# Offset convolution on one row-shifted map copy, third-row taps split over the two partition halves

A Trainium2 kernel in raw Bass, reviewed for correctness before it was run.

## The reference

~~~python
import numpy as np
import jax
import jax.numpy as jnp
def _softmax(x, axis=-1):
    return jax.nn.softmax(x, axis=axis)
def _gelu(x):
    return jax.nn.gelu(x, approximate=True)
def _silu(x):
    return jax.nn.silu(x)
def _sigmoid(x):
    return jax.nn.sigmoid(x)
def _layernorm(x, axis=-1, eps=1e-05):
    m = jnp.mean(x, axis=axis, keepdims=True)
    v = jnp.var(x, axis=axis, keepdims=True)
    return (x - m) / jnp.sqrt(v + eps)
def _scatter_add(tgt, idx, src, axis=0):
    return tgt.at[idx].add(src)
def _segment_sum(src, seg, n):
    return jax.ops.segment_sum(src, seg, n)
kernel_name = 'mk_conv_preact_d2_conv_nchw256_r4_b4fd0d'
def setup_inputs(seed: int=0):
    np.random.seed(seed)
    _w = jnp.asarray
    def _rec_inputs():
        import jax
        import jax.numpy as jnp
        _gk = jax.random.key(seed)
        x = -0.0003482 + 1 * jax.random.normal(jax.random.fold_in(_gk, 1), (8, 64, 24, 24), jnp.float32)
        return x
    x = _rec_inputs()
    def _L0_conv_setup():
        import jax, jax.numpy as jnp
        import numpy as np
        B, C, H, W, P_OUT = (8, 64, 24, 24, 64)
        EPS = 1e-05
        def _bilinear_sample(maps, coords):
            N, Hm, Wm = maps.shape
            cy = jnp.clip(coords[..., 0], 0.0, Hm - 1)
            cx = jnp.clip(coords[..., 1], 0.0, Wm - 1)
            y0 = jnp.floor(cy)
            x0 = jnp.floor(cx)
            y0i = y0.astype(jnp.int32)
            x0i = x0.astype(jnp.int32)
            y1i = jnp.minimum(y0i + 1, Hm - 1)
            x1i = jnp.minimum(x0i + 1, Wm - 1)
            dy = cy - y0
            dx = cx - x0
            flat = maps.reshape(N, Hm * Wm)
            def g(yi, xi):
                return jnp.take_along_axis(flat, yi * Wm + xi, axis=1)
            v00 = g(y0i, x0i)
            v01 = g(y0i, x1i)
            v10 = g(y1i, x0i)
            v11 = g(y1i, x1i)
            top = v00 + (v01 - v00) * dx
            bot = v10 + (v11 - v10) * dx
            return top + (bot - top) * dy
        key = jax.random.key(seed)
        k0, k1, k2 = jax.random.split(key, 3)
        x = jax.random.normal(k0, (B, C, H, W), jnp.float32)
        w_off = jax.random.normal(k1, (2 * C, C, 3, 3), jnp.float32) * 0.01
        gamma = jnp.ones((C,), jnp.float32)
        beta = jnp.zeros((C,), jnp.float32)
        w_pw = jax.random.normal(k2, (P_OUT, C), jnp.float32) * (1.0 / np.sqrt(C))
        return {'x': x, 'w_off': w_off, 'gamma': gamma, 'beta': beta, 'w_pw': w_pw}
    _L0_conv_all = _L0_conv_setup()
    _L0_conv_in = {k: v for k, v in _L0_conv_all.items() if k in ('w_off', 'gamma', 'beta', 'w_pw')}
    del _L0_conv_all
    def _L1_conv_setup():
        import jax, jax.numpy as jnp
        import numpy as np
        ITER_N = 5
        def covpool(x):
            M = x.shape[-1]
            xc = x - x.mean(axis=-1, keepdims=True)
            return jnp.einsum('bcm,bdm->bcd', xc, xc) / M
        def sqrtm_ns(A, iter_n=ITER_N):
            C = A.shape[-1]
            I = jnp.eye(C, dtype=A.dtype)
            normA = jnp.trace(A, axis1=-2, axis2=-1)[:, None, None]
            Y = A / normA
            Z = jnp.broadcast_to(I, A.shape)
            for i in range(iter_n):
                T = 0.5 * (3.0 * I - Z @ Y)
                Y_new = Y @ T
                if i < iter_n - 1:
                    Z = T @ Z
                Y = Y_new
            return Y * jnp.sqrt(normA)
        key = jax.random.key(seed)
        k1, k2, k3 = jax.random.split(key, 3)
        B, C, H, W = (32, 64, 16, 16)
        r = 8
        x = jax.random.normal(k1, (B, C, H, W), dtype=jnp.float32)
        w1 = jax.random.normal(k2, (C // r, C), dtype=jnp.float32) * 0.05
        b1 = jnp.zeros((C // r,), dtype=jnp.float32)
        w2 = jax.random.normal(k3, (C, C // r), dtype=jnp.float32) * 0.05
        b2 = jnp.zeros((C,), dtype=jnp.float32)
        return {'x': x, 'w1': w1, 'b1': b1, 'w2': w2, 'b2': b2}
    _L1_conv_all = _L1_conv_setup()
    _L1_conv_in = {k: v for k, v in _L1_conv_all.items() if k in ('w1', 'b1', 'w2', 'b2')}
    del _L1_conv_all
    return {'x': x, 'L0_conv_w_off': _L0_conv_in['w_off'], 'L0_conv_gamma': _L0_conv_in['gamma'], 'L0_conv_beta': _L0_conv_in['beta'], 'L0_conv_w_pw': _L0_conv_in['w_pw'], 'L1_conv_w1': _L1_conv_in['w1'], 'L1_conv_b1': _L1_conv_in['b1'], 'L1_conv_w2': _L1_conv_in['w2'], 'L1_conv_b2': _L1_conv_in['b2']}
def reference(x, L0_conv_w_off, L0_conv_gamma, L0_conv_beta, L0_conv_w_pw, L1_conv_w1, L1_conv_b1, L1_conv_w2, L1_conv_b2):
    import jax
    import jax.numpy as jnp
    def _L0_conv_ref(x, w_off, gamma, beta, w_pw):
        import jax, jax.numpy as jnp
        import numpy as np
        B, C, H, W, P_OUT = (8, 64, 24, 24, 64)
        EPS = 1e-05
        def _bilinear_sample(maps, coords):
            N, Hm, Wm = maps.shape
            cy = jnp.clip(coords[..., 0], 0.0, Hm - 1)
            cx = jnp.clip(coords[..., 1], 0.0, Wm - 1)
            y0 = jnp.floor(cy)
            x0 = jnp.floor(cx)
            y0i = y0.astype(jnp.int32)
            x0i = x0.astype(jnp.int32)
            y1i = jnp.minimum(y0i + 1, Hm - 1)
            x1i = jnp.minimum(x0i + 1, Wm - 1)
            dy = cy - y0
            dx = cx - x0
            flat = maps.reshape(N, Hm * Wm)
            def g(yi, xi):
                return jnp.take_along_axis(flat, yi * Wm + xi, axis=1)
            v00 = g(y0i, x0i)
            v01 = g(y0i, x1i)
            v10 = g(y1i, x0i)
            v11 = g(y1i, x1i)
            top = v00 + (v01 - v00) * dx
            bot = v10 + (v11 - v10) * dx
            return top + (bot - top) * dy
        b, c, h, w = x.shape
        xp = jnp.pad(x, ((0, 0), (0, 0), (1, 1), (1, 1)))
        hp, wp = (h + 2, w + 2)
        offsets = jax.lax.conv_general_dilated(xp, w_off, window_strides=(1, 1), padding=((1, 1), (1, 1)), dimension_numbers=('NCHW', 'OIHW', 'NCHW'))
        off = offsets.reshape(b * c, hp * wp, 2)
        gy, gx = jnp.meshgrid(jnp.arange(hp, dtype=jnp.float32), jnp.arange(wp, dtype=jnp.float32), indexing='ij')
        grid = jnp.stack([gy.ravel(), gx.ravel()], axis=-1)
        coords = off + grid[None]
        sampled = _bilinear_sample(xp.reshape(b * c, hp, wp), coords)
        xd = sampled.reshape(b, c, hp, wp)[:, :, 1:-1, 1:-1]
        mean = jnp.mean(xd, axis=(0, 2, 3), keepdims=True)
        var = jnp.var(xd, axis=(0, 2, 3), keepdims=True)
        xn = (xd - mean) * jax.lax.rsqrt(var + EPS)
        xn = xn * gamma[None, :, None, None] + beta[None, :, None, None]
        xr = jax.nn.relu(xn)
        return jnp.einsum('bchw,oc->bohw', xr, w_pw)
    def _L1_conv_ref(x, w1, b1, w2, b2):
        import jax, jax.numpy as jnp
        import numpy as np
        ITER_N = 5
        def covpool(x):
            M = x.shape[-1]
            xc = x - x.mean(axis=-1, keepdims=True)
            return jnp.einsum('bcm,bdm->bcd', xc, xc) / M
        def sqrtm_ns(A, iter_n=ITER_N):
            C = A.shape[-1]
            I = jnp.eye(C, dtype=A.dtype)
            normA = jnp.trace(A, axis1=-2, axis2=-1)[:, None, None]
            Y = A / normA
            Z = jnp.broadcast_to(I, A.shape)
            for i in range(iter_n):
                T = 0.5 * (3.0 * I - Z @ Y)
                Y_new = Y @ T
                if i < iter_n - 1:
                    Z = T @ Z
                Y = Y_new
            return Y * jnp.sqrt(normA)
        B, C, h, w = x.shape
        xf = x.reshape(B, C, h * w)
        cov = covpool(xf)
        cov_sqrt = sqrtm_ns(cov, ITER_N)
        v = cov_sqrt.mean(axis=1)
        hdn = jax.nn.relu(jnp.einsum('oc,bc->bo', w1, v) + b1)
        a = jax.nn.sigmoid(jnp.einsum('oc,bc->bo', w2, hdn) + b2)
        return a[:, :, None, None] * x
    def _gn(v, G=32, eps=1e-05):
        B_, C_, H_, W_ = v.shape
        g = v.reshape(B_, G, C_ // G, H_, W_)
        m = jnp.mean(g, axis=(2, 3, 4), keepdims=True)
        s = jnp.var(g, axis=(2, 3, 4), keepdims=True)
        return ((g - m) / jnp.sqrt(s + eps)).reshape(v.shape)
    def _ln_c(v, eps=1e-06):
        m = jnp.mean(v, axis=1, keepdims=True)
        s = jnp.var(v, axis=1, keepdims=True)
        return (v - m) / jnp.sqrt(s + eps)
    def _ln_t(v, eps=1e-05):
        m = jnp.mean(v, axis=-1, keepdims=True)
        s = jnp.var(v, axis=-1, keepdims=True)
        return (v - m) / jnp.sqrt(s + eps)
    def _to_tokens(v):
        B_, C_, H_, W_ = v.shape
        return v.reshape(B_, C_, H_ * W_).transpose(0, 2, 1)
    def _from_tokens(t, like):
        B_, C_, H_, W_ = like.shape
        return t.transpose(0, 2, 1).reshape(B_, C_, H_, W_)
    x = x + _L0_conv_ref(_gn(x), L0_conv_w_off, L0_conv_gamma, L0_conv_beta, L0_conv_w_pw)
    x = x + _L1_conv_ref(_gn(x), L1_conv_w1, L1_conv_b1, L1_conv_w2, L1_conv_b2)
    return x
_drawn_inputs = setup_inputs
def setup_inputs(seed=0):
    import zlib
    import numpy as np
    out = dict(_drawn_inputs(seed))
    spreads = {'L0_conv_gamma': (1.0, 0.2),
     'L0_conv_beta': (0.0, 0.1),
     'L1_conv_b1': (0.0, 0.8),
     'L1_conv_b2': (0.0, 0.533)}
    factors = {'L1_conv_w1': 58.38, 'L1_conv_w2': 8.0}
    for name, (base, spread) in spreads.items():
        noise = np.random.default_rng([zlib.crc32(name.encode()), seed]).standard_normal(out[name].shape)
        drawn = base * np.exp(spread * noise) if base else spread * noise
        out[name] = jnp.asarray(drawn.astype(out[name].dtype))
    for name, factor in factors.items():
        out[name] = (out[name] * factor).astype(out[name].dtype)
    return out
~~~

## The kernel before

This version passed the check below.

Parts that the change does not touch are left out, as marked.

~~~python
import concourse.bass as bass
from concourse import mybir
from contextlib import ExitStack
def deform_conv_then_covariance_attention(nc, x, w_off, gamma, beta, w_pw, w1, b1, w2, b2, out):
    f32 = mybir.dt.float32
    i32 = mybir.dt.int32
    u32 = mybir.dt.uint32
    ALU = mybir.AluOpType
    ACT = mybir.ActivationFunctionType
    AXX = mybir.AxisListType.X
    MAX = bass.bass_isa.ReduceOp.max
    P = 128
    B, C, H, W = x.shape
    HID = w1.shape[0]
    T = B // 2
    PIX = H * W
    HH = H // 2
    Q = HH * W
    GR = W + 4
    GN = GR * GR
    GW = GR * (GR + 1)
    MR, MC = HH + 2, W + 2
    PAIRS = HH + 1
    PC = 2 * W
    CA = (PAIRS + 1) // 2
    BANK = 512
    F0 = BANK - CA * PC
    TP = Q // 3
    MAGIC = 1.5 * 2.0 ** 23
    ITERS = 5
    G2 = B // 2
    OUT_GROUPS = ((0, 3), (3, B))
    OUT_SPLIT = 5
    EPS = 1e-5
    ONE_BITS = 0x3F800000
    x_pair = x.rearrange("(t par) c h w -> (par c) t (h w)", par=2)
    x_half = x.rearrange("b c (hh r) w -> hh c b (r w)", hh=2)
    out_half = out.rearrange("b c (hh r) w -> hh c b (r w)", hh=2)
    w_off_rows = w_off.rearrange("(c par) i kh kw -> par c (i kh kw)", par=2)
    ctx = ExitStack()
    with ctx:
        def sb(name, shape, dt=f32):
            return ctx.enter_context(nc.sbuf_tensor(name, shape, dt))
        def sem(name):
            return ctx.enter_context(nc.semaphore(name))
        xp_ = sb("x_pairs", [P, T, PIX])
        xh = sb("x_halves", [P, B, Q])
        gmap = sb("gmap", [P, B, GW])
        gcol = sb("gmap_columns", [P, 2, GW])
        hmap = sb("hmap", [P, B, MR, MC])
        wn = sb("w_off_natural", [P, C * 9])
        wt = sb("w_off_taps", [P, 6, P])
        wpn = sb("w_pw_natural", [P, P])
        wpt = sb("w_pw_blocks", [P, P])
        w1n = sb("w1_natural", [HID, 2, C])
        w1t = sb("w1_t", [P, HID])
        w2n = sb("w2_natural", [P, HID])
        w2t = sb("w2_t", [HID, P])
        gb = sb("gamma_beta", [P, 2])
        b1s = sb("b1_col", [HID, 1])
        b2s = sb("b2_col", [P, 1])
        ident = sb("ident", [P, P])
        lane = sb("lane", [P, 2, 32])
        lanet = sb("lane_of_partition", [P, 2, 32])
        halves = sb("one_half", [P, 32])
        pairm = sb("mean_of_group_pair", [P, P])
        halfm = sb("mean_of_halves", [P, P])
        halfd = sb("deviation_from_halves", [P, P])
        quadm = sb("mean_of_group_halves", [P, P])
        quadd = sb("deviation_from_group_halves", [P, P])
        ones = sb("ones", [P, P])
        id64 = sb("ident_per_image", [P, C])
        id15 = sb("ident_times_1_5", [P, C])
        eps = sb("eps", [P, 1])
        neg1 = sb("minus_one", [P, 1])
        iotaq = sb("position", [P, B, Q])
        iotag = sb("map_coordinate", [P, GR])
        f_row0 = sb("offset_row_base", [P, 1])
        chan = sb("channel", [P, 1])
# ... lines 80 to 106 left out
        slo = sb("slot_offset", [P, 2])
        slm = sb("slot_map", [P, GR, GR])
        tent = sb("slot_tents", [P, 2, GR])
        tentb = sb("slot_tents_falling", [P, 2, GR])
        slrow = sb("slot_rows", [P, GR])
        slval = sb("slot_value", [P, 1])
        st2 = sb("bn_stats", [P, B, 6])
# ... lines 114 to 130 left out
        YZ = sb("ns_y_z", [P, T, 2, C])
# ... lines 132 to 142 left out
        gmap_d = nc.dram_tensor("gmap_scratch", [B * C, GN], f32).ap()
        off_d = nc.dram_tensor("offset_scratch", [P * B * Q, 2], f32).ap()
        off_dv = off_d.rearrange("(p b q) k -> p b (q k)", p=P, b=B)
        ps = ctx.enter_context(nc.psum_tensor("ps", [P, 8, BANK], f32))
        psf = ps[:, 0:4, :].rearrange("p (u k) n -> p u (k n)", u=2)
        pstat = ps[:, 4, :]
        NS_HALF = ((0, T // 2), (T // 2, T))
        P_BANK, YZ_BANK = (0, 3), (1, 2)
        X1_BANK = (0, 1, 2, 3, 5, 6, 7, 0)
        X1_ACT = (0, 4, 5, 6)
        COV_BANK = (7, 3)
        pcov = [ps[:, bank, 0:T // 2 * P].rearrange("p (t c) -> p t c", c=P) for bank in COV_BANK]
        var3 = pstat[:, 128:128 + B]
        stat3 = pstat[:, 64:64 + 6 * B].rearrange("p (m b k) -> p m b k", m=3, b=B)
        x_in = [sem(f"x_tile_in_{t}") for t in range(T)]
        xh_in = sem("x_halves_in")
        w_in = sem("w_off_in")
        small_in = sem("small_inputs_in")
        wpn_zero = sem("w_pw_zeroed")
        pool_steps = sem("pool_steps")
        dve_steps = sem("dve_steps")
        act_steps = sem("act_steps")
        consts = sem("constants_ready")
        positions_ok = sem("positions_ready")
        maps_zero = sem("maps_zeroed")
        mats = sem("averaging_matrices_ready")
        wtrans = sem("weights_transposed")
        wready = sem("weights_ready")
        gn1_mv = sem("gn1_mean_var_ready")
        gn1_ps = sem("gn1_group_in_psum")
        gn1_v = sem("gn1_var_ready")
        gn1_sd = sem("gn1_std_ready")
        gn1_ok = sem("gn1_scale_ready")
        gm_ok = sem("conv_map_ready")
        maps_in = [sem(f"map_copies_in_{k}") for k in range(2)]
        hm_ok = sem("half_map_ready")
        conv_ok = sem("offsets_in_psum")
        off_ok = sem("offsets_in_sbuf")
        dx_ok = sem("x_differences_ready")
        left_ok = sem("left_differences_ready")
        abs_ok = sem("abs_offsets_ready")
        image_done = sem("buffers_free_for_image")
        gmap_saved = sem("gmap_in_dram")
        off_saved = sem("offsets_in_dram")
        along = sem("steps_along_rows")
        across = sem("steps_across_rows")
        dve_held = sem("dve_held")
        pool_held = sem("pool_held")
        loop_steps = sem("far_loop_steps")
        late_steps = sem("dve_late_steps")
        slot_put = sem("slot_values_put")
        after_steps = sem("after_rounds_steps")
        excess_ok = sem("offset_excess_ready")
        count_ok = sem("far_count_ready")
        most_ok = sem("far_count_max_ready")
        rounds_ok = sem("rounds_ready")
        rows_ok = sem("gather_rows_ready")
        slot_map_in = sem("slot_map_in")
        slot_off_in = sem("slot_offset_in")
        bn_mv = sem("bn_mean_var_ready")
        bn_ps = sem("bn_channel_in_psum")
        bn_v = sem("bn_var_ready")
# ... lines 205 to 238 left out
        class Steps:
            def __init__(self, eng, s, base=0, carrier=None):
                self.eng, self.s, self.base, self.n, self.carrier = eng, s, base, 0, carrier
            def then(self, ins):
                self.n = self.n + 1
                ins.then_inc(self.s, 1)
            def wait(self):
                self.eng.wait_ge(self.s, self.base + self.n)
                if self.carrier is not None:
                    self.eng.sem_inc(self.carrier, 1)
            def link(self, ins):
                self.then(ins)
                self.wait()
        def interior(b, p0, r0, c0):
            return gmap[p0:p0 + C, b, 0:GN].rearrange("p (r k) -> p r k", k=GR)[:, r0:r0 + H, c0:c0 + W]
        def conv_window(image_map, first, pairs):
            win = image_map[:, first:first + 2 * GR * pairs].rearrange("p (m k) -> p m k", k=2 * GR)
            return win[:, :, 0:2 * (GR - 2)].rearrange("p m (a k) -> p m a k", a=2)[:, :, :, 0:W]
        def windows(ap, n, step):
            return bass.AP(ap.tensor, ap.offset, [list(ap.ap[0]), [step, n]] + [list(d) for d in ap.ap[1:]])
        def rows(ap):
            return ap.rearrange("p (r k) -> p r k", k=W)
        def rows3(ap):
            return ap.rearrange("p d (r k) -> p d r k", k=W)
        block = ctx.enter_context(nc.Block())
        @block.sync
        def _(sp):
            sp.dma_start(xp_[:, 0, :], x_pair[:, 0, :]).then_inc(x_in[0], 16)
            for t in range(1, T):
                sp.dma_start(xp_[:, t, :], x_pair[:, t, :]).then_inc(x_in[t], 16)
            def small_inputs(hh):
                half = slice(C * hh, C * hh + C)
                sp.dma_start(wpn[half, half], w_pw).then_inc(small_in, 16)
                sp.dma_start(w1n[:, hh, :], w1).then_inc(small_in, 16)
                sp.dma_start(w2n[half, :], w2).then_inc(small_in, 16)
                sp.dma_start(gb[half, 0:1], gamma.rearrange("(c k) -> c k", k=1)).then_inc(small_in, 16)
                sp.dma_start(gb[half, 1:2], beta.rearrange("(c k) -> c k", k=1)).then_inc(small_in, 16)
                sp.dma_start(b2s[half, :], b2.rearrange("(c k) -> c k", k=1)).then_inc(small_in, 16)
                if hh == 1:
                    sp.dma_start(b1s[:], b1.rearrange("(c k) -> c k", k=1)).then_inc(small_in, 16)
            def save_map(b):
                sp.dma_start(gmap_d[bass.ds(b * C, C), :], gmap[0:C, b, 0:GN]).then_inc(gmap_saved, 16)
            def save_offsets(b):
                sp.wait_ge(off_ok, b + 1)
                sp.dma_start(off_dv[:, b, :], off[:, b].rearrange("p q k -> p (q k)")).then_inc(off_saved, 16)
            sp.wait_ge(wpn_zero, 1)
            small_inputs(0)
            for b in range(1, B):
                sp.wait_ge(gm_ok, b + 1)
                if b > 1:
                    sp.wait_ge(conv_ok, b - 1)
                for dst, src in ((gmap[C:P, b, 0:GN - GR], gmap[0:C, b, GR:GN]),
                                 (gcol[0:C, b % 2, 0:GN], gmap[0:C, b, 0:GN]),
                                 (gcol[C:P, b % 2, 0:GN - 1], gmap[0:C, b, 1:GN])):
                    sp.dma_start(dst, src).then_inc(maps_in[b % 2], 16)
                if b == 1:
                    save_map(0)
                else:
                    save_offsets(b - 2)
                save_map(b)
                if b == 3:
                    small_inputs(1)
            for b in range(B - 2, B):
                save_offsets(b)
            for first, end in OUT_GROUPS:
                sp.wait_ge(yo_ok[0], min(end, OUT_SPLIT))
                if end > OUT_SPLIT:
                    sp.wait_ge(yo_ok[1], end - OUT_SPLIT)
                for hh in range(2):
                    sp.dma_start(out_half[hh][:, first:end, :],
                                 yo[C * hh:C * hh + C, first:end, :]).then_inc(out_done, 16)
            sp.wait_ge(gmap_saved, 16 * B)
            sp.wait_ge(off_saved, 16 * B)
            sp.wait_ge(out_done, 16 * 2 * len(OUT_GROUPS))
        @block.gpsimd
        def _(pool):
            steps = Steps(pool, pool_steps)
            nc.gpsimd.memset(gmap[:, :, 0:2 * GR + 2], 0.0).then_inc(maps_zero, 1)
            nc.gpsimd.memset(gmap[:, :, (H + 1) * GR + 2:GW], 0.0).then_inc(maps_zero, 1)
            nc.gpsimd.memset(windows(gmap[:, :, 3 * GR - 2:3 * GR + 2], H - 1, GR), 0.0).then_inc(maps_zero, 1)
            nc.gpsimd.memset(hmap[:, :, 0:MR:MR - 1, :], 0.0).then_inc(maps_zero, 1)
            nc.gpsimd.memset(hmap[:, :, 1:MR - 1, 0:MC:MC - 1], 0.0).then_inc(maps_zero, 1)
            whole = dict(allow_small_or_imprecise_dtypes=True)
            steps.link(nc.gpsimd.iota(iotaq[:], [[1, B * Q]], base=0, channel_multiplier=0, **whole))
            steps.link(nc.gpsimd.iota(iotag[:], [[1, GR]], base=-1, channel_multiplier=0, **whole))
            steps.link(nc.gpsimd.iota(f_row0[:], [[0, 1]], base=0, channel_multiplier=B * Q, **whole))
            steps.link(nc.gpsimd.iota(rowcol0[:, 1:2], [[0, 1]], base=1, channel_multiplier=0, **whole))
            for hh in range(2):
                half = slice(C * hh, C * hh + C)
                steps.link(nc.gpsimd.iota(chan[half], [[0, 1]], base=0, channel_multiplier=1, **whole))
                steps.link(nc.gpsimd.iota(rowcol0[half, 0:1], [[0, 1]], base=1 + HH * hh, channel_multiplier=0,
                                          **whole))
            pool.sem_inc(positions_ok, 1)
            pool.wait_ge(conv_ok, B - 1)
            for hh in range(2):
                pool.dma_start(xh[C * hh:C * hh + C], x_half[hh]).then_inc(xh_in, 16)
            def gather(n):
                pool.wait_ge(rows_ok, n)
                if not isinstance(n, int):
                    pool.sem_inc(pool_held, 1)
                nc.gpsimd.indirect_dma_start(slo[:], None, off_d, bass.IndirectOffsetOnAxis(gidx[:, 0:1], 0)
                                             ).then_inc(slot_off_in, 16)
                nc.gpsimd.indirect_dma_start(slm[:].rearrange("p r k -> p (r k)"), None, gmap_d,
                                             bass.IndirectOffsetOnAxis(gidx[:, 1:2], 0)).then_inc(slot_map_in, 16)
            pool.wait_ge(gmap_saved, 16 * B)
# ... lines 344 to 348 left out
            more = nc.gpsimd.value_load(most[0:1, :].bitcast(i32))
            with nc.gpsimd.If(more > ONE_BITS):
                pool.wait_ge(rounds_ok, 1)
                rounds = nc.gpsimd.value_load(mosti[0:1, :])
                with nc.gpsimd.Fori(0, rounds) as n:
                    gather(n + 2)
        @block.scalar
        def _(act):
# ... lines 357 to 361 left out
            def normalised(b):
                t, src = b // 2, slice(C * (b % 2), C * (b % 2) + C)
                full = xp_[src, t, :].rearrange("p (r k) -> p r k", k=W)
                return full, dict(func=ACT.Identity, bias=nb1[src, t:t + 1], scale=r1[src, t:t + 1])
            def fill_gmap(b):
                if b == 0:
# ... lines 368 to 373 left out
            def fill_hmap(b):
                full, gn = normalised(b)
                nc.scalar.activation(hmap[0:C, b, 1:MR, 1:1 + W], full[:, 0:MR - 1, :], **gn)
                nc.scalar.activation(hmap[C:P, b, 0:MR - 1, 1:1 + W], full[:, HH - 1:H, :], **gn).then_inc(hm_ok, 1)
            def left_differences(b, par):
                act.wait_ge(dx_ok, b + 1)
                if b >= 2:
                    act.wait_ge(image_done, b)
                nc.scalar.copy(rows3(hrow[:, par]), windows(dx[:, par, 0:HH, 0:W], 3, MC - 1)).then_inc(left_ok, 1)
            def save_offsets(b, par):
                act.wait_ge(conv_ok, b + 1)
                flat = off[:, b].rearrange("p q k -> p (q k)")
                nc.scalar.copy(flat[0:C], psf[0:C, par, F0 + PC:F0 + PC + 2 * Q])
                nc.scalar.copy(flat[C:P], psf[C:P, par, F0:F0 + 2 * Q]).then_inc(off_ok, 1)
            def offset_parts(b, par):
                act.wait_ge(off_ok, b + 1)
                kq = off[:, b].rearrange("p q k -> p k q")
                if b >= 2:
                    act.wait_ge(across, 3 * (b - 2) + 1)
                nc.scalar.activation(pos[:, par], kq, ACT.Relu)
                if b >= 2:
                    act.wait_ge(across, 3 * (b - 2) + 3)
                nc.scalar.activation(ab[:, par], kq, ACT.Abs).then_inc(abs_ok, 1)
            gn1_std(1, 0, 1)
            act.wait_ge(gn1_ok, 1)
            fill_gmap(0)
            act.wait_ge(wtrans, 1)
            nc.scalar.copy(wt[0:C, 4:6, :].rearrange("p a n -> p (a n)"), ps[0:C, 6, 0:2 * P]).then_inc(wready, 1)
            fill_hmap(0)
            fill_gmap(1)
            fill_hmap(1)
            for b in range(B):
                if b == 0:
                    left_differences(0, 0)
                    gn1_std(2, 1, T)
                    act.wait_ge(gn1_ok, 2)
                    fill_gmap(2)
                save_offsets(b, b % 2)
                offset_parts(b, b % 2)
                if b:
                    left_differences(b, b % 2)
                if b + 3 < B:
                    fill_gmap(b + 3)
                if b + 2 < B:
                    fill_hmap(b + 2)
            act.wait_ge(wtrans, 2)
            nc.scalar.copy(wpt[:], ps[:, 7, 0:P])
            nc.scalar.copy(w1t[:], ps[:, 7, P:P + HID])
            nc.scalar.copy(w2t[:], ps[0:HID, 7, 2 * P:3 * P]).then_inc(wready, 1)
            act.wait_ge(image_done, B + 1)
            nc.scalar.activation(xr[:], far[:], ACT.Relu, bias=neg1[:]).then_inc(excess_ok, 1)
            act.wait_ge(excess_ok, 1)
            nc.scalar.activation(xr[:], xr[:], ACT.Sign, accum_out=count[:]).then_inc(count_ok, 1)
            act.wait_ge(bn_v, 1)
            nc.scalar.activation(bnv[:, 0:1], bnv[:, 0:1], ACT.Sqrt, bias=eps[:]).then_inc(bn_sd, 1)
# ... lines 429 to 433 left out
            def copy_x1(b):
                act.wait_ge(x1_stats_ok, b + 1)
                nc.scalar.copy(x1[:, b], ps[:, X1_BANK[b], 0:Q]).then_inc(x1_early, 1)
            def gn2_std(g):
                half = slice(G2 * g, G2 * g + G2)
                act.wait_ge(gn2_vps, g + 1)
                nc.scalar.activation(q3[:, half], var3[:, half], ACT.Sqrt, bias=eps[:]).then_inc(gn2_sd, 1)
            def copy_transposed(b):
                act.wait_ge(xt_ps, b + 1)
                nc.scalar.copy(xt[:, b // 2, :, :, b % 2, :].rearrange("p a h c -> p (a h) c"),
                               ps[0:TP, 5 + b % 2, 0:3 * P].rearrange("p (a c) -> p a c", c=C)).then_inc(xt_ok, 1)
            for b in X1_ACT[:2]:
                copy_x1(b)
# ... lines 447 to 457 left out
            for k in range(ITERS - 2):
                act.wait_ge(yz_ps, 2 * k + 2)
                nc.scalar.copy(YZ[:, T // 2:T].rearrange("p t m c -> p (t m c)"),
                               ps[:, YZ_BANK[1], 0:T * C]).then_inc(yz_ok[1], 1)
            act.wait_ge(hid_ps, 1)
            nc.scalar.activation(hd[:], pstat[0:HID, 256:256 + B].rearrange("p (a n) -> p a n", a=2), ACT.Relu,
                                 bias=b1s[:]).then_inc(hid_ok, 1)
            act.wait_ge(att_ps, 1)
            nc.scalar.activation(att[:].rearrange("p (t par) -> p par t", par=2),
                                 pstat[:, 320:320 + B].rearrange("p (a n) -> p a n", a=2), ACT.Sigmoid,
                                 bias=b2s[:]).then_inc(att_ok, 1)
            act.wait_ge(out_scale_ok, 1)
            for b in range(OUT_SPLIT, B):
                nc.scalar.activation(yo[:, b, :], x1[:, b, :], ACT.Identity, bias=c1[:, b:b + 1],
                                     scale=s1[:, b:b + 1]).then_inc(yo_ok[1], 1)
        @block.tensor
        def _(pe):
            mm = nc.tensor.matmul
            def stay_busy(n, bank):
                for _ in range(n):
                    mm(ps[:, bank, 0:P], ident[:], ident[:], start=True, stop=True)
            def gn1_group(g, t0, t1):
                pe.wait_ge(gn1_mv, g)
                n = 2 * (t1 - t0)
                rhs = mv1[:, t0:t1, :].rearrange("p t k -> p (t k)")
                mm(pstat[:, 2 * t0:2 * t0 + n], pairm[:], rhs, start=True, stop=True).then_inc(gn1_ps, 1)
            pe.wait_ge(consts, 1)
            stay_busy(4, 7)
            pe.wait_ge(mats, 1)
            gn1_group(1, 0, 1)
            pe.wait_ge(w_in, 32)
            taps = wn[:].rearrange("p (i k) -> p k i", k=9)
            def tap_to(rows, bank, at, k):
                return mm(ps[rows, bank, P * at:P * at + P], taps[:, k, :], ident[:], start=True, stop=True)
            lower, upper = slice(0, C), slice(C, P)
            for at, (first, second) in enumerate(((0, 3), (1, 4), (2, 5), (6, 7))):
                tap_to(lower, 5, at, first)
                tap_to(upper, 5, at, second)
            tap_to(lower, 6, 0, 7)
            last = tap_to(lower, 6, 1, 8)
            last.then_inc(wtrans, 1)
            stay_busy(8, 7)
            def conv(b, par, copies=0, between=None):
                pe.wait_ge(gm_ok, b + 1)
                columns = between is None
                if columns:
                    pe.wait_ge(maps_in[par], 16 * 3 * copies)
                both, one = gmap[:, b], gmap[0:C, b]
                steps = [(wt[:, kx, :], both, 0, kx) for kx in range(3)]
                if columns:
                    steps += [(wt[:, 3, :], gcol[:, par], 2, 0)]
                else:
                    steps += [(wt[0:C, 3, :], one, 2, 0), (wt[0:C, 4, :], one, 2, 1)]
                steps += [(wt[0:C, 5, :], one, 2, 2)]
                for m0, m1, col in ((0, CA, F0), (CA, PAIRS, BANK)):
                    n = PC * (m1 - m0)
                    for k, (taps, image_map, ky, kx) in enumerate(steps):
                        last = mm(psf[:, par, col:col + n], taps,
                                  conv_window(image_map, ky * GR + kx + 2 + 2 * GR * m0, m1 - m0),
                                  start=(k == 0), stop=(k == len(steps) - 1))
                    if between is not None and m0 == 0:
                        between()
                last.then_inc(conv_ok, 1)
            pe.wait_ge(wready, 2)
            conv(0, 0, between=lambda: gn1_group(2, 1, T))
            conv(1, 1, copies=1)
            with nc.tensor.Fori(1, T) as t:
                for par in range(2):
                    pe.wait_ge(off_ok, 2 * t + par - 1)
                    conv(2 * t + par, par, copies=t + par)
            pe.wait_ge(small_in, 16 * 13)
            nc.tensor.transpose(ps[:, 7, 0:P], wpn[:], ident[:])
            nc.tensor.transpose(ps[:, 7, P:P + HID], w1n[:].rearrange("p a n -> p (a n)"), ident[0:HID, 0:HID])
            nc.tensor.transpose(ps[0:HID, 7, 2 * P:3 * P], w2n[:], ident[:]).then_inc(wtrans, 1)
            def start_x1(b):
                mm(ps[:, X1_BANK[b], 0:Q], ident[:], xh[:, b, :], start=True, stop=False)
            pe.wait_ge(xh_in, 32)
            pe.wait_ge(off_ok, B)
            for b in range(B - 2):
                start_x1(b)
            pe.wait_ge(wready, 3)
            pe.wait_ge(slot_map_in, 16)
            stay_busy(26, 7)
            pe.wait_ge(bn_mv, 1)
            mm(pstat[:, 32:34], halfm[:], mv2[:], start=True, stop=True)
            mm(pstat[:, 34:36], halfd[:], mv2[:], start=True, stop=True).then_inc(bn_ps, 1)
            stay_busy(15, 7)
            start_x1(B - 2)
            def pointwise(b):
                pe.wait_ge(xr_ok, b // 2 + 1)
                mm(ps[:, X1_BANK[b], 0:Q], wpt[:], xr[:, b, :], start=False, stop=True).then_inc(pw_ok, 1)
            def gn2_group(g):
                pe.wait_ge(gn2_mv, g + 1)
                rhs = mv3[:, G2 * g:G2 * g + G2, :].rearrange("p b k -> p (b k)")
                for k, mat in enumerate((quadm, quadd, halfm)):
                    at = 64 + 2 * B * k + 2 * G2 * g
                    last = mm(pstat[:, at:at + 2 * G2], mat[:], rhs, start=True, stop=True)
                last.then_inc(gn2_ps, 1)
            def gn2_var(g):
                pe.wait_ge(gn2_q, g + 1)
                half = slice(G2 * g, G2 * g + G2)
                mm(var3[:, half], quadm[:], q3[:, half], start=True, stop=True).then_inc(gn2_vps, 1)
            def transposes(b):
                pe.wait_ge(xn_ok, b + 1)
                if b >= 2:
                    pe.wait_ge(xt_ok, b - 1)
                else:
                    pe.wait_ge(x1_early, X1_ACT.index(X1_BANK.index(5 + b)) + 1)
                for k in range(3):
                    last = nc.tensor.transpose(ps[0:TP, 5 + b % 2, P * k:P * k + P],
                                               xn[:, b, TP * k:TP * k + TP], ident[:])
                last.then_inc(xt_ps, 1)
            def covariance(t):
# ... lines 571 to 575 left out
                for k in range(3):
                    for hh in range(2):
                        m = xt[:, t, k, hh].rearrange("p a c -> p (a c)")
                        last = mm(pcov[t // (T // 2)][:, t % (T // 2)], m, m, start=(k == 0 and hh == 0), stop=(k == 2 and hh == 1))
                last.then_inc(cov_ps, 1)
            for b in range(G2 + 2):
# ... lines 582 to 592 left out
            for b in range(G2):
                transposes(b)
            pe.wait_ge(x1_early, len(X1_ACT))
            stay_busy(2, 7)
            gn2_var(1)
            covariance(0)
            covariance(1)
            def products(t0, t1, bank, left, right, width):
                for t in range(t0, t1):
                    for par in range(2):
                        h = slice(C * par, C * par + C)
                        last = mm(ps[h, bank, width * (t - t0):width * (t - t0 + 1)], left[h, t], right[h, t],
                                  start=True, stop=True)
                return last
            def vectors(col, left, right):
                for t in range(T):
                    for par in range(2):
                        h = slice(C * par, C * par + C)
                        last = mm(pstat[h, col + t:col + t + 1], left[h, t], right[h, t:t + 1], start=True, stop=True)
                last.then_inc(vec_ps, 1)
            Y, Z = YZ[:, :, 0], YZ[:, :, 1]
            both = YZ[:].rearrange("p t m c -> p t (m c)")
            def first_products(g):
                pe.wait_ge(y_ok, g + 1)
# ... lines 617 to 619 left out
            pe.wait_ge(dg_ok, 1)
            mm(pstat[:, 192:192 + B], ones[:], dg[:], start=True, stop=True).then_inc(tr_ps, 1)
            covariance(T - 2)
            covariance(T - 1)
# ... lines 624 to 627 left out
            for k in range(ITERS - 2):
                for g, (t0, t1) in enumerate(NS_HALF):
                    pe.wait_ge(yz_ok[g], k + 1)
                    products(t0, t1, P_BANK[g], Z, Y, C).then_inc(p_ps, 1)
                stay_busy(1, 5)
                for g, (t0, t1) in enumerate(NS_HALF):
                    pe.wait_ge(t_ok, 2 * k + g + 1)
                    products(t0, t1, YZ_BANK[g], Tm, both, 2 * C).then_inc(yz_ps, 1)
                stay_busy(1, 5)
            pe.wait_ge(vec_ok, 1)
# ... lines 638 to 640 left out
            pe.wait_ge(vec_ok, 3)
            mm(pstat[0:HID, 256:256 + B], w1t[:], vv[:].rearrange("p a n -> p (a n)"), start=True,
               stop=True).then_inc(hid_ps, 1)
            pe.wait_ge(hid_ok, 1)
            mm(pstat[:, 320:320 + B], w2t[:], hd[:].rearrange("p a n -> p (a n)"), start=True,
               stop=True).then_inc(att_ps, 1)
        @block.vector
        def _(dve):
            v = nc.vector
            steps = Steps(dve, dve_steps)
            link, then, wait = steps.link, steps.then, steps.wait
            for j in range(32):
                v.memset(lane[:, 0, j:j + 1], float(j))
# ... lines 654 to 663 left out
            for q in range(0, P, 32):
                blk = slice(q, q + 32)
                last = v.tensor_tensor(ident[blk, blk], lane[blk, 0], lanet[blk, 0], ALU.is_equal)
            last.then_inc(consts, 1)
            for q in range(0, P, 32):
                blk = slice(q, q + 32)
                last = v.scalar_tensor_tensor(pairm[blk, blk], lane[blk, 1], lanet[blk, 1, 0:1], halves[blk],
                                              ALU.is_equal, ALU.mult)
# ... lines 672 to 681 left out
            def late_constants():
# ... lines 683 to 686 left out
                link(v.tensor_tensor(quadm[:].rearrange("p (g k) -> p g k", k=2), *over(halfm, 2), ALU.add))
                then(v.tensor_scalar(halfm[:], halfm[:], 0.5, None, ALU.mult))
                then(v.tensor_scalar(id15[:], id64[:], 1.5, None, ALU.mult))
                link(v.tensor_scalar(quadm[:], quadm[:], 0.25, None, ALU.mult))
                v.tensor_tensor(halfd[:], ident[:], halfm[:], ALU.subtract)
                then(v.tensor_tensor(quadd[:], ident[:], quadm[:], ALU.subtract))
# ... lines 693 to 714 left out
            dve.wait_ge(wtrans, 1)
            v.tensor_copy(wt[:, 0:4, :].rearrange("p a n -> p (a n)"), ps[:, 5, 0:4 * P]).then_inc(wready, 1)
            gn1_mean_var(1, T)
            def differences(b, par):
# ... lines 719 to 757 left out
            late_constants()
            image_step(0, 0, ahead=False, before=False)
            with nc.vector.Fori(0, T - 1) as t:
                for k in range(2):
                    image_step(2 * t + 1 + k, 1 - k)
            image_step(B - 1, 1, ahead=False)
            image_step(B, 0, ahead=False, current=False)
            dve.wait_ge(image_done, B + 1)
            xdf = xd[:].rearrange("p b q -> p (b q)")
            farf = far[:].rearrange("p b q -> p (b q)")
            maskf = mask[:].rearrange("p b q -> p (b q)")
            iotaf = iotaq[:].rearrange("p b q -> p (b q)")
            at, row, col, img, rr = (sl[:, j:j + 1] for j in range(5))
            def find_slot(steps):
                link, then = steps.link, steps.then
                for dst, by, mark in ((row, W, then), (img, Q, link)):
                    mark(v.tensor_scalar(dst, at, 1.0 / by, 0.5 / by - 0.5, ALU.mult, ALU.add))
                for dst, mark in ((row, then), (img, link)):
                    mark(v.tensor_scalar(dst, dst, MAGIC, MAGIC, ALU.add, ALU.subtract))
                v.tensor_tensor(gidx[:, 0:1], at, f_row0[:], ALU.add)
# ... lines 778 to 781 left out
                link(v.tensor_tensor(slr[:], slr[:], rowcol0[:], ALU.add))
            def sample_slot(n, steps):
                link = steps.link
                dve.wait_ge(slot_off_in, 16 * n)
# ... lines 786 to 814 left out
            with v.If(more > ONE_BITS):
# ... lines 816 to 818 left out
                with v.Fori(0, rounds) as n:
                    PER = 23
# ... lines 821 to 855 left out
            def x1_stats(b):
                dve.wait_ge(pw_ok, b + 1)
                v.bn_stats(st3[:, b, :], ps[:, X1_BANK[b], 0:Q]).then_inc(x1_stats_ok, 1)
            def gn2_mean_var(g):
                dve.wait_ge(x1_stats_ok, G2 * g + G2)
# ... lines 861 to 863 left out
            def gn2_second(g):
# ... lines 865 to 867 left out
                link(v.tensor_tensor(q3[:, half], g3[:, 1, half, 0], g3[:, 1, half, 0], ALU.mult))
                v.tensor_tensor(q3[:, half], q3[:, half], mv3[:, half, 1], ALU.add).then_inc(gn2_q, 1)
            def center(g):
                half = slice(G2 * g, G2 * g + G2)
# ... lines 872 to 882 left out
            def copy_x1(b):
                v.tensor_copy(x1[:, b], ps[:, X1_BANK[b], 0:Q]).then_inc(x1_late, 1)
            for b in range(G2):
                x1_stats(b)
# ... lines 887 to 922 left out
            wait()
            def of_product(out, half, plus):
                t0, t1 = NS_HALF[half]
                prod = ps[:, P_BANK[half], 0:(t1 - t0) * C].rearrange("p (t c) -> p t c", c=C)
# ... lines 927 to 930 left out
            for k in range(ITERS - 2):
# ... lines 932 to 935 left out
                v.tensor_copy(YZ[:, 0:T // 2].rearrange("p t m c -> p (t m c)"),
                              ps[:, YZ_BANK[0], 0:T * C]).then_inc(yz_ok[0], 1)
            dve.wait_ge(yz_ok[0], ITERS - 1)
            dve.wait_ge(yz_ok[1], ITERS - 1)
# ... lines 940 to 949 left out
            last.then_inc(vec_ok, 1)
            dve.wait_ge(x1_early, len(X1_ACT))
            dve.wait_ge(att_ok, 1)
            link(v.tensor_tensor(ar[:], att[:], r3[:], ALU.mult))
# ... lines 954 to 959 left out
_INS = ['x', 'L0_conv_w_off', 'L0_conv_gamma', 'L0_conv_beta', 'L0_conv_w_pw',
        'L1_conv_w1', 'L1_conv_b1', 'L1_conv_w2', 'L1_conv_b2']
_OUTS = [((8, 64, 24, 24), 'float32')]
def kernel(**inputs):
# ... lines 964 to 969 left out
    for name in _INS:
        a = _np.ascontiguousarray(inputs[name])
        arrays[f"in_{name}_dram"] = a
        args.append(nc.dram_tensor(f"in_{name}_dram", a.shape, _mybir.dt.from_np(a.dtype), kind="ExternalInput").ap())
    for i, (shape, dtype) in enumerate(_OUTS):
        dt = _mybir.dt.from_np(_np.dtype(dtype))
        args.append(nc.dram_tensor(f"out_{i}_dram", shape, dt, kind="ExternalOutput").ap())
# ... lines 977 to 980 left out
~~~

## The change

The offset convolution drops the column-shifted buffer `gcol` and its two DMAs per image, leaving one on-chip copy per image: the map shifted by a row in partitions 64 to 127. Taps of kernel rows 0 and 1 still run as three 128-row matmuls per chunk. Taps of kernel row 2 run as 64-row matmuls, on the lower half for the first chunk and the upper half for the second, so that neighbouring matmuls use different row groups and different PSUM banks. The image loop on TensorE is unrolled, and SyncE no longer waits for an earlier convolution before it copies a map.

~~~diff
--- before.py
+++ after.py
@@ -45,9 +45,8 @@
             return ctx.enter_context(nc.semaphore(name))
         xp_ = sb("x_pairs", [P, T, PIX])
         xh = sb("x_halves", [P, B, Q])
         gmap = sb("gmap", [P, B, GW])
-        gcol = sb("gmap_columns", [P, 2, GW])
         hmap = sb("hmap", [P, B, MR, MC])
         wn = sb("w_off_natural", [P, C * 9])
         wt = sb("w_off_taps", [P, 6, P])
         wpn = sb("w_pw_natural", [P, P])
@@ -173,9 +172,9 @@
         gn1_v = sem("gn1_var_ready")
         gn1_sd = sem("gn1_std_ready")
         gn1_ok = sem("gn1_scale_ready")
         gm_ok = sem("conv_map_ready")
-        maps_in = [sem(f"map_copies_in_{k}") for k in range(2)]
+        shifted_in = [sem(f"map_shifted_by_a_row_in_{k}") for k in range(2)]
         hm_ok = sem("half_map_ready")
         conv_ok = sem("offsets_in_psum")
         off_ok = sem("offsets_in_sbuf")
         dx_ok = sem("x_differences_ready")
@@ -284,14 +283,9 @@
             sp.wait_ge(wpn_zero, 1)
             small_inputs(0)
             for b in range(1, B):
                 sp.wait_ge(gm_ok, b + 1)
-                if b > 1:
-                    sp.wait_ge(conv_ok, b - 1)
-                for dst, src in ((gmap[C:P, b, 0:GN - GR], gmap[0:C, b, GR:GN]),
-                                 (gcol[0:C, b % 2, 0:GN], gmap[0:C, b, 0:GN]),
-                                 (gcol[C:P, b % 2, 0:GN - 1], gmap[0:C, b, 1:GN])):
-                    sp.dma_start(dst, src).then_inc(maps_in[b % 2], 16)
+                sp.dma_start(gmap[C:P, b, 0:GN - GR], gmap[0:C, b, GR:GN]).then_inc(shifted_in[b % 2], 16)
                 if b == 1:
                     save_map(0)
                 else:
                     save_offsets(b - 2)
@@ -397,9 +391,9 @@
             gn1_std(1, 0, 1)
             act.wait_ge(gn1_ok, 1)
             fill_gmap(0)
             act.wait_ge(wtrans, 1)
-            nc.scalar.copy(wt[0:C, 4:6, :].rearrange("p a n -> p (a n)"), ps[0:C, 6, 0:2 * P]).then_inc(wready, 1)
+            nc.scalar.copy(wt[:, 4:6, :].rearrange("p a n -> p (a n)"), ps[:, 6, 0:2 * P]).then_inc(wready, 1)
             fill_hmap(0)
             fill_gmap(1)
             fill_hmap(1)
             for b in range(B):
@@ -489,43 +483,36 @@
             taps = wn[:].rearrange("p (i k) -> p k i", k=9)
             def tap_to(rows, bank, at, k):
                 return mm(ps[rows, bank, P * at:P * at + P], taps[:, k, :], ident[:], start=True, stop=True)
             lower, upper = slice(0, C), slice(C, P)
-            for at, (first, second) in enumerate(((0, 3), (1, 4), (2, 5), (6, 7))):
-                tap_to(lower, 5, at, first)
-                tap_to(upper, 5, at, second)
-            tap_to(lower, 6, 0, 7)
-            last = tap_to(lower, 6, 1, 8)
+            for at, (first, second) in enumerate(((0, 3), (1, 4), (2, 5), (6, 6), (7, 7), (8, 8))):
+                tap_to(lower, 5 + at // 4, at % 4, first)
+                last = tap_to(upper, 5 + at // 4, at % 4, second)
             last.then_inc(wtrans, 1)
             stay_busy(8, 7)
             def conv(b, par, copies=0, between=None):
                 pe.wait_ge(gm_ok, b + 1)
-                columns = between is None
-                if columns:
-                    pe.wait_ge(maps_in[par], 16 * 3 * copies)
-                both, one = gmap[:, b], gmap[0:C, b]
-                steps = [(wt[:, kx, :], both, 0, kx) for kx in range(3)]
-                if columns:
-                    steps += [(wt[:, 3, :], gcol[:, par], 2, 0)]
-                else:
-                    steps += [(wt[0:C, 3, :], one, 2, 0), (wt[0:C, 4, :], one, 2, 1)]
-                steps += [(wt[0:C, 5, :], one, 2, 2)]
-                for m0, m1, col in ((0, CA, F0), (CA, PAIRS, BANK)):
-                    n = PC * (m1 - m0)
-                    for k, (taps, image_map, ky, kx) in enumerate(steps):
-                        last = mm(psf[:, par, col:col + n], taps,
-                                  conv_window(image_map, ky * GR + kx + 2 + 2 * GR * m0, m1 - m0),
-                                  start=(k == 0), stop=(k == len(steps) - 1))
-                    if between is not None and m0 == 0:
-                        between()
+                if between is None:
+                    pe.wait_ge(shifted_in[par], 16 * copies)
+                chunks = ((0, CA, F0, slice(0, C), 0), (CA, PAIRS, BANK, slice(C, P), GR))
+                for m0, m1, col, _, _ in chunks:
+                    for kx in range(3):
+                        mm(psf[:, par, col:col + PC * (m1 - m0)], wt[:, kx, :],
+                           conv_window(gmap[:, b], kx + 2 + 2 * GR * m0, m1 - m0), start=(kx == 0), stop=False)
+                if between is not None:
+                    between()
+                for kx in range(3):
+                    for m0, m1, col, half, shift in chunks:
+                        last = mm(psf[:, par, col:col + PC * (m1 - m0)], wt[half, 3 + kx, :],
+                                  conv_window(gmap[half, b], 2 * GR - shift + kx + 2 + 2 * GR * m0, m1 - m0),
+                                  start=False, stop=(kx == 2))
                 last.then_inc(conv_ok, 1)
             pe.wait_ge(wready, 2)
             conv(0, 0, between=lambda: gn1_group(2, 1, T))
             conv(1, 1, copies=1)
-            with nc.tensor.Fori(1, T) as t:
-                for par in range(2):
-                    pe.wait_ge(off_ok, 2 * t + par - 1)
-                    conv(2 * t + par, par, copies=t + par)
+            for b in range(2, B):
+                pe.wait_ge(off_ok, b - 1)
+                conv(b, b % 2, copies=(b + 1) // 2)
             pe.wait_ge(small_in, 16 * 13)
             nc.tensor.transpose(ps[:, 7, 0:P], wpn[:], ident[:])
             nc.tensor.transpose(ps[:, 7, P:P + HID], w1n[:].rearrange("p a n -> p (a n)"), ident[0:HID, 0:HID])
             nc.tensor.transpose(ps[0:HID, 7, 2 * P:3 * P], w2n[:], ident[:]).then_inc(wtrans, 1)
~~~

## The check

The check is the build for the chip, then a run in the instruction-level simulator with its race detector on. The run must end, and the outputs must be finite and agree with the reference within bounds. The ways it can end:

A. it passes
B. a data race: two accesses to the same memory (SBUF, PSUM or DRAM) that nothing orders, a PSUM bank conflict among them
C. a semaphore race: a wait that different increments can meet, or an increment or clear that is not ordered with a wait and can change what the wait sees
D. deadlock or hang: instructions wait on each other for ever, whether the build finds the cycle, the simulator stops, or the run times out
E. NaN or inf turns up in an output or on the way
F. wrong values: finite, but they differ from the reference by more than the check allows
G. a read of memory that was never written or still holds another tile's data, or an access out of bounds
H. the build refuses the kernel: no space, an operand or instruction that the hardware rules do not allow, or a check of the builder such as low-precision accumulation
I. the chip stops the program with an error

## The review, before the run

**Window arithmetic.** GR = 28, GN = 784, GW = 812, CA = 7, PAIRS = 13. Upper index i holds lower index i + 28, so `2 * GR - shift` reads kernel row 2 in both halves. The second chunk starts at most at 28 + 2 + 2 + 392 = 424. Its last element is 424 + 280 + 49 = 753, inside the 756 copied elements. For image 0, which gets no copy, upper row 26 comes from the border memset. Safe.

**Weights.** The six `tap_to` pairs fill bank 5 with slots 0 to 3 and bank 6 with slots 4 and 5, on all 128 partitions. DVE copies `wt[:, 0:4]` and ACT now copies `wt[:, 4:6]` on 128 partitions. `conv` waits for `wready` at 2, so no slot is read unwritten. Taps 6, 7 and 8 stand in both halves, as `wt[half, 3 + kx, :]` needs.

**PSUM.** Chunk 0 lies in columns 176 to 511 of the first bank and chunk 1 in 288 columns of the second. Each bank has one `start=True` and one accumulation group. The two row tiles write different banks, so they do not meet the row-tile collision described in the Trainium skill's "PSUM — Partial Sum Buffer". `gn1_group` in between writes bank 4. Bank reuse for image b waits for `off_ok` at b - 1, as before. The completion increment on the last matmul covers earlier ones, because matmuls complete in order.

**Counts.** `copies=(b + 1) // 2` gives 1, 2, 2, 3, 3, 4 for b = 2 to 7. `shifted_in[1]` gets images 1, 3, 5, 7 and `shifted_in[0]` gets 2, 4, 6. The totals agree and no wait is unreachable. `between` depends only on DVE work that does not need the convolution, so no cycle appears.

**Data buffers.** Every image has its own slice of `gmap`, so removing `sp.wait_ge(conv_ok, b - 1)` opens no write-after-read on data. `gcol`, which needed that wait, is gone.

**Semaphore reuse, the least trusted place.** The old wait had a second job. Copies of images b - 2 and b share `shifted_in[b % 2]`, and `conv_ok >= b - 1` meant that conv(b - 2) had passed its wait before copy b was issued. What orders them now?

- SyncE's own order: iteration b - 1 ends after `save_offsets(b - 3)`, which waits for `off_ok >= b - 2`. That proves only conv(b - 3).
- `gm_ok >= b + 1`: ACT calls `fill_gmap(b)` in its iteration b - 3, after `save_offsets(b - 3, ...)` waited for `conv_ok >= b - 2`. That again proves only conv(b - 3).
- `save_offsets(b - 2)` would prove conv(b - 2), but it comes after the copy in the same iteration.

Take b = 3. Copy 3 needs `gm_ok >= 4` and conv(0). Conv(1) waits for `shifted_in[1] >= 16`, and nobody else waits for copy 1. Copies 1 and 3 may both be in flight, so part of copy 3's sixteen increments can help meet the wait meant for copy 1. Conv(1) may then read `gmap[C:P, 1]` before it is complete. The pairs (2, 4), (3, 5), (4, 6) and (5, 7) have the same gap.

One issuing queue does not close it. The Trainium skill's "DMA: Bandwidth & Descriptors" says that completion is not FIFO per issuing engine and that two in-flight DMAs on one semaphore can satisfy a wait early. The rest of the kernel respects this: `x_in` has one semaphore per tile, and `gmap_saved`, `small_in` and `xh_in` are waited for only at their totals.

With likely timing copy 1 lands long before copy 3 starts, so values would probably be right. A detector that works from ordering should still report the semaphore. Three semaphores, one per image, or the old wait would close it. The main doubt is whether the detector treats DMAs of one queue as ordered.

**Numerics.** Only the fp32 summation order changes. The 64-row operands at partition 64 are legal, as `products` already uses that base.

Chances: A 0.29, B 0.05, C 0.58, D 0.01, E 0.01, F 0.02, G 0.01, H 0.02, I 0.01.

Forecast: C

## The result

The version failed with a semaphore race.

~~~text
SemaphoreRace: SP (I-73) increments semaphore 124:map_shifted_by_a_row_in_1 from 16 to 32 and is not ordered after PE (I-415)'s wait for it >= 16, which can be met by SP (I-64) (incremented it to 16) and also by this update: on hardware the wait may pass after either.
~~~

## The repair

A later version passed the same check. Against the failing version:

~~~diff
--- before.py
+++ after.py
@@ -167,19 +167,19 @@
         mats = sem("averaging_matrices_ready")
         wtrans = sem("weights_transposed")
         wready = sem("weights_ready")
         gn1_mv = sem("gn1_mean_var_ready")
         gn1_ps = sem("gn1_group_in_psum")
         gn1_v = sem("gn1_var_ready")
         gn1_sd = sem("gn1_std_ready")
         gn1_ok = sem("gn1_scale_ready")
         gm_ok = sem("conv_map_ready")
-        shifted_in = [sem(f"map_shifted_by_a_row_in_{k}") for k in range(2)]
+        shifted_in = [sem(f"map_{b}_shifted_by_a_row_in") for b in range(B)]
         hm_ok = sem("half_map_ready")
         conv_ok = sem("offsets_in_psum")
         off_ok = sem("offsets_in_sbuf")
         dx_ok = sem("x_differences_ready")
         left_ok = sem("left_differences_ready")
         abs_ok = sem("abs_offsets_ready")
         image_done = sem("buffers_free_for_image")
         gmap_saved = sem("gmap_in_dram")
         off_saved = sem("offsets_in_dram")
@@ -278,19 +278,19 @@
             def save_map(b):
                 sp.dma_start(gmap_d[bass.ds(b * C, C), :], gmap[0:C, b, 0:GN]).then_inc(gmap_saved, 16)
             def save_offsets(b):
                 sp.wait_ge(off_ok, b + 1)
                 sp.dma_start(off_dv[:, b, :], off[:, b].rearrange("p q k -> p (q k)")).then_inc(off_saved, 16)
             sp.wait_ge(wpn_zero, 1)
             small_inputs(0)
             for b in range(1, B):
                 sp.wait_ge(gm_ok, b + 1)
-                sp.dma_start(gmap[C:P, b, 0:GN - GR], gmap[0:C, b, GR:GN]).then_inc(shifted_in[b % 2], 16)
+                sp.dma_start(gmap[C:P, b, 0:GN - GR], gmap[0:C, b, GR:GN]).then_inc(shifted_in[b], 16)
                 if b == 1:
                     save_map(0)
                 else:
                     save_offsets(b - 2)
                 save_map(b)
                 if b == 3:
                     small_inputs(1)
             for b in range(B - 2, B):
                 save_offsets(b)
@@ -483,41 +483,41 @@
             taps = wn[:].rearrange("p (i k) -> p k i", k=9)
             def tap_to(rows, bank, at, k):
                 return mm(ps[rows, bank, P * at:P * at + P], taps[:, k, :], ident[:], start=True, stop=True)
             lower, upper = slice(0, C), slice(C, P)
             for at, (first, second) in enumerate(((0, 3), (1, 4), (2, 5), (6, 6), (7, 7), (8, 8))):
                 tap_to(lower, 5 + at // 4, at % 4, first)
                 last = tap_to(upper, 5 + at // 4, at % 4, second)
             last.then_inc(wtrans, 1)
             stay_busy(8, 7)
-            def conv(b, par, copies=0, between=None):
+            def conv(b, par, between=None):
                 pe.wait_ge(gm_ok, b + 1)
                 if between is None:
-                    pe.wait_ge(shifted_in[par], 16 * copies)
+                    pe.wait_ge(shifted_in[b], 16)
                 chunks = ((0, CA, F0, slice(0, C), 0), (CA, PAIRS, BANK, slice(C, P), GR))
                 for m0, m1, col, _, _ in chunks:
                     for kx in range(3):
                         mm(psf[:, par, col:col + PC * (m1 - m0)], wt[:, kx, :],
                            conv_window(gmap[:, b], kx + 2 + 2 * GR * m0, m1 - m0), start=(kx == 0), stop=False)
                 if between is not None:
                     between()
                 for kx in range(3):
                     for m0, m1, col, half, shift in chunks:
                         last = mm(psf[:, par, col:col + PC * (m1 - m0)], wt[half, 3 + kx, :],
                                   conv_window(gmap[half, b], 2 * GR - shift + kx + 2 + 2 * GR * m0, m1 - m0),
                                   start=False, stop=(kx == 2))
                 last.then_inc(conv_ok, 1)
             pe.wait_ge(wready, 2)
             conv(0, 0, between=lambda: gn1_group(2, 1, T))
-            conv(1, 1, copies=1)
+            conv(1, 1)
             for b in range(2, B):
                 pe.wait_ge(off_ok, b - 1)
-                conv(b, b % 2, copies=(b + 1) // 2)
+                conv(b, b % 2)
             pe.wait_ge(small_in, 16 * 13)
             nc.tensor.transpose(ps[:, 7, 0:P], wpn[:], ident[:])
             nc.tensor.transpose(ps[:, 7, P:P + HID], w1n[:].rearrange("p a n -> p (a n)"), ident[0:HID, 0:HID])
             nc.tensor.transpose(ps[0:HID, 7, 2 * P:3 * P], w2n[:], ident[:]).then_inc(wtrans, 1)
             def start_x1(b):
                 mm(ps[:, X1_BANK[b], 0:Q], ident[:], xh[:, b, :], start=True, stop=False)
             pe.wait_ge(xh_in, 32)
             pe.wait_ge(off_ok, B)
             for b in range(B - 2):
~~~

## Which parts matter

Each of these was run through the same check:

- only the part of the repair at lines 176 to 176 (from `shifted_in = [sem(f"map_shifted_by_a_row_in_{k}") for k in range(2)]`) of the failing version: failed with a semaphore race ("SemaphoreRace: SP (I-73) increments semaphore 124:map_1_shifted_by_a_row_in from 16 to 32 and is not ordered after PE (I-415)'s wait for it >= 16, which can be met by SP (I-64) (incremented it to 16) and also by this update: on hardware the wait may pass after either.")
- only the part of the repair at lines 287 to 287 (from `sp.dma_start(gmap[C:P, b, 0:GN - GR], gmap[0:C, b, GR:GN]).then_inc(sh`) of the failing version: was refused by the build ("IndexError: list index out of range /   line 964, in kernel: deform_conv_then_covariance_attention(nc, *args) /   line 263, in deform_conv_then_covariance_attention: @block.sync")
- only the part of the repair at lines 511 to 514 (from `conv(1, 1, copies=1)`) of the failing version: failed with a data race ("RaceCondition: Single-core race (core 0) / READ(gmap) without proper synchronization with prior op WRITE(gmap) that updates map_shifted_by_a_row_in_1 to 16, but this READ only waited on map_shifted_by_a_row_in_1 >= 0. The prior op is SDMA packets on HWDGE queue of SP (qSPDynamicHW) engines 0,1,2,3,4,5,6,7,8,9,10,11,12,13,14,15 (#10 on engine 0). / Prior Instruction I-64 :  SP DMACopy wait:S[conv_map_ready]>=2 out=[dt.float32@gmap_set+416556:[[6496, 64], [1, 756]]] in=[dt.float32@gmap_set+840:[[6496, 64], [1, 756]]] queue=qSPDynamicHW mode=Copy oob_is_err")
- the repair without its part at lines 176 to 176 (from `shifted_in = [sem(f"map_shifted_by_a_row_in_{k}") for k in range(2)]`) of the failing version: was refused by the build ("IndexError: list index out of range /   line 964, in kernel: deform_conv_then_covariance_attention(nc, *args) /   line 263, in deform_conv_then_covariance_attention: @block.sync")
- the repair without its part at lines 287 to 287 (from `sp.dma_start(gmap[C:P, b, 0:GN - GR], gmap[0:C, b, GR:GN]).then_inc(sh`) of the failing version: failed with a semaphore race ("SemaphoreRace: SP (I-73) increments semaphore 124:map_1_shifted_by_a_row_in from 16 to 32 and is not ordered after PE (I-415)'s wait for it >= 16, which can be met by SP (I-64) (incremented it to 16) and also by this update: on hardware the wait may pass after either.")
- the repair without its part at lines 492 to 495 (from `def conv(b, par, copies=0, between=None):`) of the failing version: failed with a data race ("RaceCondition: Single-core race (core 0) / READ(gmap) without proper synchronization with prior op WRITE(gmap) that updates map_1_shifted_by_a_row_in to 16, but this READ only waited on map_1_shifted_by_a_row_in >= 0. The prior op is SDMA packets on HWDGE queue of SP (qSPDynamicHW) engines 0,1,2,3,4,5,6,7,8,9,10,11,12,13,14,15 (#10 on engine 0). / Prior Instruction I-64 :  SP DMACopy wait:S[conv_map_ready]>=2 out=[dt.float32@gmap_set+416556:[[6496, 64], [1, 756]]] in=[dt.float32@gmap_set+840:[[6496, 64], [1, 756]]] queue=qSPDynamicHW mode=Copy oob_is_err")

## Why

**The fault.** Two things in SyncE's loop over images meet here. The change deleted `if b > 1:` / `sp.wait_ge(conv_ok, b - 1)`. It also kept only two semaphores for the copies, chosen by `shifted_in[b % 2]`.

In the passing version the deleted wait did two things. It stopped a copy from overwriting a `gcol` slot still being read. It also ensured that conv(b - 2) had passed its own wait before copy b raised the same semaphore again. Removing `gcol` ended the first need but not the second.

**Counting to the message.** `shifted_in[1]` is raised for images 1, 3, 5 and 7.
- Copy 1 takes it from 0 to 16. This is the message's I-64.
- Copy 3 takes it from 16 to 32. This is I-73.
- conv(1) waits for 16 * 1 = 16, and conv(3) waits for 16 * ((3 + 1) // 2) = 32. The wait for `>= 16`, I-415, is therefore conv(1)'s.

Copy 3 is not ordered after conv(1)'s wait. In the code shown it has two predecessors that follow a convolution:
- `save_offsets(0)`, in SyncE's iteration b = 2, waits for `off_ok` at 1.
- `sp.wait_ge(gm_ok, 4)` depends on ScalarE's `fill_gmap(3)`, which follows a wait for `conv_ok` at 1.

Both prove only conv(0). `save_offsets(1)` would prove conv(1), but SyncE issues it after copy 3. Increments from copy 3 can therefore meet a wait meant for copy 1 alone, which is what the tool states.

By the same counting the pairs (2, 4), (3, 5), (4, 6) and (5, 7) are open as well. The tool named only the first.

**The repair.** It gives every image its own semaphore: `B` of them, `.then_inc(shifted_in[b], 16)` on the copy, and `pe.wait_ge(shifted_in[b], 16)` in `conv`. Each semaphore of images 1 to 7 then receives 16 once, and its only wait asks for that total. No other increment can meet it, so this is a cure and not a silencing of the check.

None of the partial repairs that were run passed.
- The larger list alone fails with the same race, because the index is still `b % 2`.
- The whole repair without its SyncE line also gives the same race.
- The SyncE line without the larger list is refused with an IndexError.
- Dropping `copies` from the calls while `conv` keeps its old wait makes the wait `16 * 0`. That gives a data race on `gmap` with `>= 0` in the message.

That data race is a product of the partial edit, not a second fault in the failing version. It does confirm that this semaphore is what orders the copy before the matmuls.

**What has nothing to do with it.** The new tap layout, the wider copy of `wt[:, 4:6, :]`, the split third-row matmuls and the unrolled TensorE loop all stand in the version that passed.

**Not settled.** Restoring the deleted wait on `conv_ok` should also close the race, at the cost of making copies 2 to 7 wait for an earlier convolution (not run). Rotating over three semaphores should do so too, since copy b is already ordered after conv(b - 3) (not run). No run shows wrong values from the race.

## On a chip

It could do harm: the Trainium skill's "DMA: Bandwidth & Descriptors" reports that on trn2, when two DMAs in flight share a semaphore, early completions of the later one let a wait pass before the earlier data has landed, and stale partitions were read. Here conv(1) could then read part of `gmap[C:P, 1]` before copy 1 wrote it. The window looks narrow, because copy 3 is issued only after conv(0) has finished, and nothing shown measures how often it would be hit.

## The review in hindsight

The review forecast C and named the exact pair in the tool's message. The deciding step was to ask what else the deleted line did: "The old wait had a second job." It then listed each remaining order before copy b and found that each "proves only conv(b - 3)", one convolution short of the conv(b - 2) that is needed.

Working b = 3 with numbers (copy 3, conv(1), `shifted_in[1] >= 16`) gave the message in advance.

It kept 0.29 for a pass because of "whether the detector treats DMAs of one queue as ordered". The run answers that: both increments come from SyncE's DMAs, and the detector still asked for order against the wait. The skill page the review cited had already given the reason not to rely on the queue. Of its three suggested fixes, a semaphore per image is the one that passed; neither three semaphores nor the restored wait was run. No real flaw.

## What to carry to other kernels

When a buffer is removed together with the wait that protected it, list everything that wait ordered, including the reuse of a DMA semaphore. For a semaphore shared by rotation over n slots, show by a line of code that the DMA of trip b is issued only after the consumer of trip b - n, or the issuing engine itself, has passed a wait for the DMA of trip b - n. Sharing one issuing queue does not supply that order. One semaphore per transfer, waited for at its full count, removes the question.
